# A change to a kernel

A Trainium2 kernel in Tile for eight cores. Each change is traced through the code before it is run; then its result is given, and at the end why.

## The inputs

From the reference program:

~~~python
kernel_name = 'mk_xattn_ffn_d1_seqx_r8_b92c80'
~~~

The reference program's inputs, by name, type and shape, before any split over the cores:

~~~text
x: bfloat16 [64, 64, 256]
ctx_2048: bfloat16 [64, 64, 256]
L0_xattn_Wq: bfloat16 [256, 256]
L0_xattn_Wk: bfloat16 [64, 256]
L0_xattn_Wv: bfloat16 [64, 256]
L0_xattn_Wfc: bfloat16 [256, 256]
L0_xattn_bfc: bfloat16 [256]
L0_ffn_gate_w: bfloat16 [8, 256]
L0_ffn_w1: bfloat16 [8, 256, 352]
L0_ffn_w2: bfloat16 [8, 176, 256]
L0_ffn_sw1: bfloat16 [176, 256]
L0_ffn_sw2: bfloat16 [176, 256]
L0_ffn_sw3: bfloat16 [256, 176]
~~~

## The kernel

This version passes the check below. Lines that stand in the diff are not repeated here, as marked.

~~~python
# ... lines 1 to 7 stand in the diff
BF16 = mybir.dt.bfloat16
U32 = mybir.dt.uint32
# ... lines 10 to 15 stand in the diff
    return {"x": sh, "ctx_2048": sh}
def kernel(tc, ins, outs):
# ... lines 18 to 42 stand in the diff
        ident = cp.tile([128, 128], BF16, name="ident")
        fc = cp.tile([128, 16], F32, name="fc")
        wq = wp.tile([128, 2, 256], BF16, name="wq")
        wkv = wp.tile([128, 256], BF16, name="wkv")
        wfc = wp.tile([128, 2, 256], BF16, name="wfc")
        bfc = cp.tile([128, 256], BF16, name="bfc")
        gw = wp.tile([8, 256], BF16, name="gw")
        swa = wp.tile([128, 2, 256], BF16, name="swa")
        swb = wp.tile([112, 256], BF16, name="swb")
# ... lines 52 to 336 stand in the diff
    n = 0
    for r in range(1, 8):
        s = logical_to_physical_core_id(base + r, arm.node_id_4)
        n += bin(get_dma_mask_from_physical(s, d)).count("1")
    return n
~~~

## The check

Each version is built for the chip and then run in the instruction-level simulator with its race detector on. The run must end, and the outputs must be finite and agree with the reference within bounds. A version can fail by a data race, a semaphore race, a deadlock, NaN or inf, wrong values, a read of memory that it has not written, or a refusal by the build. The simulator fills memory that was never written with NaN and refuses most reads of bytes that still belong to an earlier tile. Tile gives a tile its slot at its first write; tiles of one tag take their slots in the order in which the code first writes them, while other ready work may be reordered; a deadlock over slots is found when the kernel is built.

## Change 1, to the kernel above

~~~diff
--- before.py
+++ after.py
@@ -1,7 +1,7 @@
+import contextlib
 import numpy as np
 import ml_dtypes
 import concourse.bass as bass
-import concourse.tile as tile
 from concourse import mybir
 from concourse.libnrt import logical_to_physical_core_id, PhysicalAddress, get_dma_mask_from_physical
 F32 = mybir.dt.float32
@@ -10,6 +10,7 @@
 ALU = mybir.AluOpType
 ACT = mybir.ActivationFunctionType
 AX = mybir.AxisListType
+ENG = mybir.EngineType
 EPS = 1e-5
 def input_shard_spec():
     sh = (("core_a", "core_b", "hbm"), None, None)
@@ -18,25 +19,23 @@
     nc = tc.nc
     out = outs[0]
     V, S, T, G = nc.vector, nc.scalar, nc.tensor, nc.gpsimd
-    ident_np = np.eye(128, dtype=ml_dtypes.bfloat16)
     p = np.arange(128)
     f32c = np.zeros((128, 16), np.float32)
     for j in range(4):
         f32c[:, j] = ((p % 32) // 8 == j)
     f32c[:, 4:12] = np.arange(8)[None, :]
-    ident_d = nc.inline_tensor(ident_np, "ident_c")
+    ident_d = nc.inline_tensor(np.eye(128, dtype=ml_dtypes.bfloat16), "ident_c")
     f32c_d = nc.inline_tensor(f32c, "f32_c")
-    import contextlib
     with contextlib.ExitStack() as es:
         cp = es.enter_context(tc.tile_pool(name="cp", bufs=1))
         wp = es.enter_context(tc.tile_pool(name="wp", bufs=1))
         ap_ = es.enter_context(tc.tile_pool(name="ap", bufs=1))
         hp_ = es.enter_context(tc.tile_pool(name="hp", bufs=2))
         ps = es.enter_context(tc.tile_pool(name="ps", bufs=1, space=bass.MemoryType.PSUM))
-        def big(name):
-            return ps.tile([128, 2, 512], F32, name=name, tag="big", bufs=3)
-        def mm(name, shape=(128, 512), dt=F32):
-            return ps.tile(list(shape), dt, name=name, tag="mm", bufs=2)
+        def bs(name, shape=(128, 512), dt=F32):
+            return ps.tile(list(shape), dt, name=name, tag="s", bufs=6)
+        def bm(name, shape=(128, 512), dt=F32):
+            return ps.tile(list(shape), dt, name=name, tag="m", bufs=2)
         recv = [ap_.tile([128, 8, 256], BF16, name=f"recv{c}") for c in range(4)]
         xs = ap_.tile([128, 4, 256], BF16, name="xs")
         cs = ap_.tile([128, 4, 256], BF16, name="cs")
@@ -52,285 +51,478 @@
         sw3 = wp.tile([128, 2, 176], BF16, name="sw3")
         w1 = wp.tile([128, 8, 2, 352], BF16, name="w1")
         w2 = wp.tile([128, 11, 256], BF16, name="w2")
+        w1p = wp.tile([128, 2, 2, 11, 8, 16], BF16, name="w1p")
         xv = ins["x"].rearrange("(c b) s d -> (b s) c d", b=2)
         cv = ins["ctx_2048"].rearrange("(c b) s d -> (b s) c d", b=2)
-        nc.sync.dma_start(out=xs[:], in_=xv)
-        nc.scalar.dma_start(out=cs[:], in_=cv)
-        nc.sync.dma_start(out=wq[:], in_=ins["L0_xattn_Wq"].rearrange("(t p) i -> p t i", p=128))
+        es.enter_context(tc.manual_schedule(engines={ENG.PE, ENG.Activation, ENG.DVE, ENG.Pool, ENG.SP}))
+        nc.sync.dma_start(out=xs[:, 0, :], in_=xv[:, 0, :])
         nc.scalar.dma_start(out=ident[:], in_=ident_d[:, :])
+        nc.scalar.dma_start(out=cs[:, 0, :], in_=cv[:, 0, :])
         nc.sync.dma_start(out=wkv[0:64, :], in_=ins["L0_xattn_Wk"][:, :])
         nc.sync.dma_start(out=wkv[64:128, :], in_=ins["L0_xattn_Wv"][:, :])
+        nc.scalar.dma_start(out=wq[:], in_=ins["L0_xattn_Wq"].rearrange("(t p) i -> p t i", p=128))
+        nc.sync.dma_start(out=xs[:, 1, :], in_=xv[:, 1, :])
+        nc.scalar.dma_start(out=cs[:, 1, :], in_=cv[:, 1, :])
+        nc.sync.dma_start(out=xs[:, 2:4, :], in_=xv[:, 2:4, :])
+        nc.sync.dma_start(out=cs[:, 2:4, :], in_=cv[:, 2:4, :])
+        nc.sync.dma_start(out=wfc[:], in_=ins["L0_xattn_Wfc"].rearrange("(t p) i -> p t i", p=128))
+        S.preload_act_table(ACT.Exp)
         nc.gpsimd.dma_start(out=fc[:], in_=f32c_d[:, :])
-        nc.sync.dma_start(out=wfc[:], in_=ins["L0_xattn_Wfc"].rearrange("(t p) i -> p t i", p=128))
+        nc.gpsimd.dma_start(out=gw[:], in_=ins["L0_ffn_gate_w"][:, :])
         nc.gpsimd.dma_start(out=bfc[:], in_=ins["L0_xattn_bfc"][:].unsqueeze(0).broadcast_to([128, 256]))
-        nc.gpsimd.dma_start(out=gw[:], in_=ins["L0_ffn_gate_w"][:, :])
+        for e in range(0, 8, 2):
+            nc.sync.dma_start(out=w1[:, e:e + 2].rearrange("p e k n -> p (e k) n"),
+                              in_=ins["L0_ffn_w1"][e:e + 2].rearrange("e (k p) n -> p (e k) n", p=128))
+        nc.sync.dma_start(out=w2[:].rearrange("p t h -> p (t h)"),
+                          in_=ins["L0_ffn_w2"].rearrange("e (i t) h -> (e i) (t h)", t=11))
         nc.sync.dma_start(out=swa[:, 0, :], in_=ins["L0_ffn_sw1"][0:128, :])
         nc.sync.dma_start(out=swa[:, 1, :], in_=ins["L0_ffn_sw2"][0:128, :])
+        nc.sync.dma_start(out=sw3[:], in_=ins["L0_ffn_sw3"].rearrange("(t p) i -> p t i", p=128))
+        nhalf = cp.tile([128, 4], F32, name="nhalf")
+        avg = cp.tile([128, 128], BF16, name="avg")
+        nones = cp.tile([128, 128], BF16, name="nones")
+        G.memset(nhalf[:], -0.5)
+        vbd = ap_.tile([128, 8, 8, 2, 9], BF16, name="vbd")
+        G.memset(vbd[:], 0.0)
+        for jp in range(2):
+            G.memset(vbd[64 * jp:64 * jp + 64, :, :, jp, 8:9], 1.0)
+        G.memset(avg[:], 1.0 / 128)
+        G.memset(nones[:], -1.0)
         G.memset(swb[:], 0.0)
         nc.gpsimd.dma_start(out=swb[0:48, :], in_=ins["L0_ffn_sw1"][128:176, :])
         nc.gpsimd.dma_start(out=swb[64:112, :], in_=ins["L0_ffn_sw2"][128:176, :])
-        nc.sync.dma_start(out=sw3[:], in_=ins["L0_ffn_sw3"].rearrange("(t p) i -> p t i", p=128))
-        for e in range(8):
-            nc.sync.dma_start(out=w1[:, e], in_=ins["L0_ffn_w1"][e].rearrange("(t p) n -> p t n", p=128))
-            nc.sync.dma_start(
-                out=w2[16 * e:16 * e + 16],
-                in_=ins["L0_ffn_w2"][e].rearrange("(t i) h -> i t h", i=16))
-        w1p = wp.tile([128, 2, 2, 11, 8, 16], BF16, name="w1p")
-        for e in range(8):
-            for k in range(2):
-                G.tensor_copy(w1p[:, k, :, :, e, :], w1[:, e, k, :].rearrange("p (w t i) -> p w t i", w=2, t=11))
-        nhalf = cp.tile([128, 4], F32, name="nhalf")
-        ec = cp.tile([128, 4, 8], F32, name="ec")
-        G.memset(nhalf[:], -0.5)
-        G.memset(ec[:], float(np.e))
-        vbd = ap_.tile([128, 4, 8, 18], BF16, name="vbd")
-        G.memset(vbd[:], 0.0)
-        G.memset(vbd[0:64, :, :, 8:9], 1.0)
-        G.memset(vbd[64:128, :, :, 17:18], 1.0)
-        S.preload_act_table(ACT.Exp)
         with tc.collective(
             replica_groups=[list(range(8))], shared_outs=[r[:] for r in recv], sems=4
         ) as cc:
-            def layernorm(c, src, dst):
-                st = hp_.tile([128, 6], F32, name="st")
-                mv = hp_.tile([128, 2], F32, name="mv")
-                ve = hp_.tile([128, 1], F32, name="ve")
-                rs = hp_.tile([128, 1], F32, name="rs")
-                V.bn_stats(out=st[:], in_=src)
-                V.bn_aggr(out=mv[:], in_=st[:])
-                G.tensor_scalar_add(ve[:], mv[:, 1:2], EPS)
-                G.tensor_tensor(out=rs[:], in0=ve[:], in1=nhalf[:, 0:1], op=ALU.pow)
-                V.tensor_scalar(out=dst, in0=src, scalar1=mv[:, 0:1], scalar2=rs[:],
+            mv1 = ap_.tile([128, 4, 2], F32, name="mv1")
+            mv2 = ap_.tile([128, 4, 2], F32, name="mv2")
+            rs1 = ap_.tile([128, 4], F32, name="rs1")
+            rs2 = ap_.tile([128, 4], F32, name="rs2")
+            def stats(c0, c1, src, mv, rs):
+                for c in range(c0, c1):
+                    st = hp_.tile([128, 6], F32, name="st")
+                    V.bn_stats(out=st[:], in_=src[:, c, :])
+                    V.bn_aggr(out=mv[:, c, :], in_=st[:])
+                ve = hp_.tile([128, c1 - c0], F32, name="ve")
+                V.tensor_scalar_add(ve[:], mv[:, c0:c1, 1], EPS)
+                G.tensor_tensor(out=rs[:, c0:c1], in0=ve[:], in1=nhalf[:, 0:c1 - c0], op=ALU.pow)
+            def norm(c, src, dst, mv, rs):
+                V.tensor_scalar(out=dst[:, c, :], in0=src[:, c, :], scalar1=mv[:, c, 0:1], scalar2=rs[:, c:c + 1],
                                 op0=ALU.subtract, op1=ALU.mult)
-            def tr4(dst_aps, pieces, name, eng):
-                pt = mm(name, (128, 1024), BF16)
-                for (off, in_ap, k, m) in pieces:
-                    T.transpose(pt[0:m, off:off + k], in_ap, ident[0:k, 0:k])
-                for (dst, srcf) in dst_aps:
-                    if eng == "s":
-                        S.copy(dst, srcf(pt))
-                    else:
-                        V.tensor_copy(dst, srcf(pt))
             ctxT = ap_.tile([128, 2, 512], BF16, name="ctxT")
-            tr4([(ctxT[:], lambda pt: pt[:, 0:1024].rearrange("p (k t) -> p k t", k=2))],
-                [(k * 512 + c * 128, cs[:, c, k * 128:(k + 1) * 128], 128, 128)
-                 for c in range(4) for k in range(2)], "pctx", "s")
-            wqT = wp.tile([128, 2, 256], BF16, name="wqT")
-            tr4([(wqT[:], lambda pt: pt[:, 0:512].rearrange("p (k o) -> p k o", k=2))],
-                [(k * 256 + o * 128, wq[:, o, k * 128:(k + 1) * 128], 128, 128)
-                 for o in range(2) for k in range(2)], "pwq", "v")
+            kT = ap_.tile([128, 2, 512], BF16, name="kT")
+            km = ap_.tile([128, 2, 8, 4, 64], BF16, name="km")
+            xn = ap_.tile([128, 4, 256], BF16, name="xn")
+            xnT = ap_.tile([128, 2, 512], BF16, name="xnT")
+            xT = ap_.tile([128, 2, 512], BF16, name="xT")
+            qT = ap_.tile([128, 2, 512], BF16, name="qT")
             wkT = wp.tile([128, 2, 8, 4, 8], BF16, name="wkT")
             wvT = wp.tile([128, 2, 64], BF16, name="wvT")
-            pkv = mm("pkv", (128, 2, 128), BF16)
-            for k in range(2):
-                T.transpose(pkv[:, k, :], wkv[:, k * 128:(k + 1) * 128], ident[:])
-            for k in range(2):
-                V.tensor_copy(wkT[:, k], pkv[:, k, 0:64].rearrange("p (g d) -> p g d", g=8)
-                              .unsqueeze(2).broadcast_to([128, 8, 4, 8]))
-            V.tensor_copy(wvT[:], pkv[:, :, 64:128])
-            xn = ap_.tile([128, 4, 256], BF16, name="xn")
-            xnT = ap_.tile([128, 2, 512], BF16, name="xnT")
-            for c in range(4):
-                layernorm(c, xs[:, c, :], xn[:, c, :])
-            for h in range(2):
-                pt = mm(f"pxn", (128, 2, 256), BF16)
-                for c2 in range(2):
-                    c = 2 * h + c2
+            wqT = wp.tile([128, 2, 256], BF16, name="wqT")
+            def transp(pt, src, c0, c1):
+                for c in range(c0, c1):
                     for k in range(2):
-                        T.transpose(pt[:, k, c2 * 128:(c2 + 1) * 128], xn[:, c, k * 128:(k + 1) * 128], ident[:])
-                V.tensor_copy(xnT[:, :, h * 256:(h + 1) * 256], pt[:])
-            kT = ap_.tile([128, 2, 512], BF16, name="kT")
-            for t in range(2):
-                pk = mm("pk")
-                for k in range(2):
-                    T.matmul(pk[:], lhsT=wkT[:, k, 4 * t:4 * t + 4].rearrange("p a b c -> p (a b c)"),
-                             rhs=ctxT[:, k, :], start=(k == 0), stop=(k == 1))
-                S.copy(kT[:, t, :], pk[:])
-            pv = mm("pv", (128, 4, 64))
-            for c in range(4):
-                for k in range(2):
-                    T.matmul(pv[:, c, :], lhsT=ctxT[:, k, c * 128:(c + 1) * 128], rhs=wvT[:, k, :],
-                             start=(k == 0), stop=(k == 1))
-            for b in range(2):
-                V.tensor_copy(vbd[64 * b:64 * b + 64, :, :, 9 * b:9 * b + 8],
-                              pv[64 * b:64 * b + 64].rearrange("p c (g d) -> p c g d", g=8))
-            qT = ap_.tile([128, 2, 512], BF16, name="qT")
-            qm = ap_.tile([128, 2, 4, 512], BF16, name="qm")
-            for h in range(2):
-                pq = mm("pq", (128, 2, 256))
+                        T.transpose(pt[:, k, (c - c0) * 128:(c - c0 + 1) * 128],
+                                    src[:, c, k * 128:(k + 1) * 128], ident[:])
+            def ctx_t(c0, c1):
+                n = (c1 - c0) * 128
+                pt = bs("pctx", (128, 2, n), BF16)
+                transp(pt, cs, c0, c1)
+                S.copy(ctxT[:, :, c0 * 128:c1 * 128], pt[:])
+            def kproj(c0, c1):
+                n = (c1 - c0) * 128
+                sl = slice(c0 * 128, c1 * 128)
+                pk = bs("pk", (128, 2, n))
                 for t in range(2):
                     for k in range(2):
-                        T.matmul(pq[:, t, :], lhsT=wqT[:, k, t * 128:(t + 1) * 128],
-                                 rhs=xnT[:, k, h * 256:(h + 1) * 256], start=(k == 0), stop=(k == 1))
-                S.copy(qT[:, :, h * 256:(h + 1) * 256], pq[:])
-                for j in range(4):
-                    for t in range(2):
-                        eng = V if t == 0 else G
-                        eng.tensor_scalar_mul(qm[:, t, j, h * 256:(h + 1) * 256],
-                                              qT[:, t, h * 256:(h + 1) * 256], fc[:, j:j + 1])
-            xb = ap_.tile([128, 4, 256], F32, name="xb")
-            G.tensor_tensor(out=xb[:], in0=xs[:], in1=bfc[:].unsqueeze(1).broadcast_to([128, 4, 256]), op=ALU.add)
-            wfcT = wp.tile([128, 2, 256], BF16, name="wfcT")
-            wfp = wp.tile([128, 2, 2, 128], BF16, name="wfp")
-            for o in range(2):
-                G.tensor_copy(wfp[:, o].rearrange("p h (a d) -> p h a d", d=8),
-                              wfc[:, o].rearrange("p (a h d) -> p h a d", h=2, d=8))
-            tr4([(wfcT[:], lambda pt: pt[:, 0:512].rearrange("p (k o) -> p k o", k=2))],
-                [(h * 256 + o * 128, wfp[:, o, h, :], 128, 128)
-                 for o in range(2) for h in range(2)], "pwfc", "v")
+                        T.matmul(pk[:, t, :], lhsT=wkT[:, k, 4 * t:4 * t + 4].rearrange("p a b c -> p (a b c)"),
+                                 rhs=ctxT[:, k, sl], start=(k == 0), stop=(k == 1))
+                S.copy(kT[:, :, sl], pk[:])
+                nb = 2 * (c1 - c0)
+                for t in range(2):
+                    for j in range(4):
+                        V.tensor_scalar_mul(km[:, t, 2 * c0:2 * c1, j, :],
+                                            kT[:, t, sl].rearrange("p (b q) -> p b q", b=nb), fc[:, j:j + 1])
+            def vproj(c0, c1):
+                nb = 2 * (c1 - c0)
+                pv = bs("pv", (128, nb, 64))
+                for b in range(nb):
+                    tok = c0 * 128 + b * 64
+                    for jp in range(2):
+                        for k in range(2):
+                            T.matmul(pv[64 * jp:64 * jp + 64, b, :], lhsT=ctxT[:, k, tok:tok + 64],
+                                     rhs=wvT[:, k, :], start=(k == 0), stop=(k == 1))
+                for jp in range(2):
+                    V.tensor_copy(vbd[64 * jp:64 * jp + 64, 2 * c0:2 * c1, :, jp, 0:8],
+                                  pv[64 * jp:64 * jp + 64].rearrange("p b (g d) -> p b g d", g=8))
+            def xn_t(c0, c1):
+                n = (c1 - c0) * 128
+                pt = bs("pxn", (128, 2, n), BF16)
+                transp(pt, xn, c0, c1)
+                V.tensor_copy(xnT[:, :, c0 * 128:c1 * 128], pt[:])
+            def qproj(c0, c1):
+                n = (c1 - c0) * 128
+                sl = slice(c0 * 128, c1 * 128)
+                pq = bs("pq", (128, 2, n))
+                for t in range(2):
+                    for k in range(2):
+                        T.matmul(pq[:, t, :], lhsT=wqT[:, k, t * 128:(t + 1) * 128], rhs=xnT[:, k, sl],
+                                 start=(k == 0), stop=(k == 1))
+                S.copy(qT[:, :, sl], pq[:])
+            def x_t(c0, c1, eng):
+                n = (c1 - c0) * 128
+                pt = bm("pxT", (128, 2, n), BF16)
+                transp(pt, xs, c0, c1)
+                eng(xT[:, :, c0 * 128:c1 * 128], pt[:])
             isq = 1.0 / float(np.sqrt(8.0))
+            PT = ap_.tile([128, 4, 4, 2, 2, 2, 64], BF16, name="PT")
+            rec = ap_.tile([128, 4, 32], F32, name="rec")
             x2 = ap_.tile([128, 4, 256], F32, name="x2")
             x2n = ap_.tile([128, 4, 256], BF16, name="x2n")
             x2nT = ap_.tile([128, 2, 512], BF16, name="x2nT")
-            for c in range(4):
-                PT = hp_.tile([128, 4, 2, 4, 64], BF16, name="PT")
-                for half in range(2):
-                    sc = big("sc")
-                    scv = sc[:].rearrange("p r (t j q) -> p r t j q", t=2, j=4)
-                    for t in range(2):
-                        for rr in range(2):
-                            r = 2 * half + rr
-                            for b in range(2):
+            tl = ap_.tile([128, 4, 8], F32, name="tl")
+            wfcT = wp.tile([128, 2, 256], BF16, name="wfcT")
+            gT = wp.tile([128, 2, 8], BF16, name="gT")
+            bfcT = wp.tile([128, 2, 128], BF16, name="bfcT")
+            gwh = wp.tile([128, 2, 8], BF16, name="gwh")
+            gwl = wp.tile([128, 2, 8], BF16, name="gwl")
+            sgn = wp.tile([128, 8], F32, name="sgn")
+            sc = {}
+            def scores(units):
+                for u in units:
+                    sc[u] = bs("sc", (128, 2, 2, 2, 64))
+                for t in range(2):
+                    for jh in range(2):
+                        for b in range(2):
+                            for u in units:
+                                c, r = divmod(u, 4)
                                 tok = c * 128 + b * 64
-                                T.matmul(scv[64 * b:64 * b + 64, rr, t],
-                                         lhsT=kT[32 * r:32 * r + 32, t, tok:tok + 64],
-                                         rhs=qm[32 * r:32 * r + 32, t, :, tok:tok + 64],
-                                         start=True, stop=True)
-                    S.activation(PT[:, 2 * half:2 * half + 2].rearrange("p r t j q -> p r (t j q)"), sc[:], ACT.Exp, scale=isq)
-                po = mm("po", (128, 8, 2, 2, 9))
+                                T.matmul(sc[u][:, t, jh, b, :],
+                                         lhsT=km[32 * r:32 * r + 32, t, 2 * c + b, 2 * jh:2 * jh + 2, :].rearrange("p j q -> p (j q)"),
+                                         rhs=qT[32 * r:32 * r + 32, t, tok:tok + 64], start=True, stop=True)
+            def exps(units):
+                for u in units:
+                    c, r = divmod(u, 4)
+                    S.activation(PT[:, c, r].rearrange("p t jh b q -> p (t jh b q)"),
+                                 sc[u][:].rearrange("p t jh b q -> p (t jh b q)"), ACT.Exp, scale=isq)
+            st_ = {}
+            def pvs(c):
+                po = bm("po", (128, 8, 2, 2, 9))
                 for g in range(8):
                     for jh in range(2):
-                        T.matmul(po[:, g, jh],
-                                 lhsT=PT[:, g % 4, g // 4, 2 * jh:2 * jh + 2, :].rearrange("p j q -> p (j q)"),
-                                 rhs=vbd[:, c, g, :], start=True, stop=True)
-                rec = hp_.tile([128, 16, 2], F32, name="rec")
-                pov = po[:].rearrange("p g jh b e -> p (g jh) b e")
-                V.reciprocal(rec[:], pov[:, :, :, 8])
-                ao = hp_.tile([128, 2, 16, 8], BF16, name="ao")
-                V.tensor_tensor(out=ao[:].rearrange("p b a d -> p a b d"), in0=pov[:, :, :, 0:8],
-                                in1=rec[:].unsqueeze(3).broadcast_to([128, 16, 2, 8]), op=ALU.mult)
-                pa = mm("pa", (128, 2, 128), BF16)
-                for b in range(2):
-                    T.transpose(pa[:, b, :], ao[:, b].rearrange("p a d -> p (a d)"), ident[:])
-                aT = hp_.tile([128, 2, 2, 64], BF16, name="aT")
-                V.tensor_copy(aT[:].rearrange("p h b q -> p b h q"),
-                              pa[:].rearrange("p b (h q) -> p b h q", h=2))
-                px = mm("px", (128, 256))
-                for h in range(2):
-                    T.matmul(px[:], lhsT=aT[:, h].rearrange("p b q -> p (b q)"), rhs=wfcT[:, h, :],
-                             start=(h == 0), stop=(h == 1))
-                V.tensor_tensor(out=x2[:, c, :], in0=px[:], in1=xb[:, c, :], op=ALU.add)
-                layernorm(c, x2[:, c, :], x2n[:, c, :])
-                p2 = mm("p2", (128, 2, 128), BF16)
-                for k in range(2):
-                    T.transpose(p2[:, k, :], x2n[:, c, k * 128:(k + 1) * 128], ident[:])
-                V.tensor_copy(x2nT[:, :, c * 128:(c + 1) * 128], p2[:])
-            gT = wp.tile([128, 2, 8], BF16, name="gT")
+                        for b in range(2):
+                            T.matmul(po[64 * b:64 * b + 64, g, jh], lhsT=PT[:, c, g % 4, g // 4, jh, b, :],
+                                     rhs=vbd[:, 2 * c + b, g], start=True, stop=True)
+                pov = po[:].rearrange("p g jh jp e -> p (g jh jp) e")
+                V.reciprocal(rec[:, c, :], pov[:, :, 8])
+                ao = hp_.tile([128, 32, 8], BF16, name="ao")
+                V.tensor_tensor(out=ao[:], in0=pov[:, :, 0:8],
+                                in1=rec[:, c, :].unsqueeze(2).broadcast_to([128, 32, 8]), op=ALU.mult)
+                st_[c] = ao
+            def tail1(c, eng):
+                ao = st_[c]
+                pa = bm("pa", (128, 2, 128), BF16)
+                for k in range(2):
+                    T.transpose(pa[:, k, :], ao[:, 16 * k:16 * k + 16].rearrange("p a d -> p (a d)"), ident[:])
+                aT = hp_.tile([128, 2, 128], BF16, name="aT")
+                eng(aT[:], pa[:])
+                px = bm("px", (128, 264))
+                T.matmul(px[:, 0:256], lhsT=avg[:], rhs=bfc[:], start=True, stop=False)
+                for k in range(2):
+                    T.matmul(px[:, 0:256], lhsT=aT[:, k, :], rhs=wfcT[:, k, :], start=False, stop=(k == 1))
+                sl = slice(c * 128, (c + 1) * 128)
+                for k in range(2):
+                    T.matmul(px[:, 256:264], lhsT=xT[:, k, sl], rhs=gT[:, k, :], start=(k == 0), stop=False)
+                for k in range(2):
+                    T.matmul(px[:, 256:264], lhsT=bfcT[:, k, :], rhs=gT[:, k, :], start=False, stop=False)
+                for k in range(2):
+                    T.matmul(px[:, 256:264], lhsT=aT[:, k, :], rhs=gwl[:, k, :], start=False, stop=False)
+                for k in range(2):
+                    T.matmul(px[:, 256:264], lhsT=aT[:, k, :], rhs=gwh[:, k, :], start=False, stop=(k == 1))
+                V.tensor_tensor(out=x2[:, c, :], in0=px[:, 0:256], in1=xs[:, c, :], op=ALU.add)
+                stats(c, c + 1, x2, mv2, rs2)
+                V.scalar_tensor_tensor(out=tl[:, c, :], in0=sgn[:], scalar=mv2[:, c, 0:1], in1=px[:, 256:264],
+                                       op0=ALU.mult, op1=ALU.add)
+                norm(c, x2, x2n, mv2, rs2)
+            def tail2(c, eng):
+                p2 = bm("p2", (128, 2, 128), BF16)
+                transp(p2, x2n, c, c + 1)
+                eng(x2nT[:, :, c * 128:(c + 1) * 128], p2[:])
+            mx = ap_.tile([128, 4, 8], F32, name="mx")
+            ix = ap_.tile([128, 4, 8], U32, name="ix")
+            dd = ap_.tile([128, 4, 8], F32, name="dd")
+            th = ap_.tile([128, 4, 8], F32, name="th")
+            ee = ap_.tile([128, 4, 8], F32, name="ee")
+            zz = ap_.tile([128, 4], F32, name="zz")
+            tt = ap_.tile([128, 4], F32, name="tt")
+            ixf = ap_.tile([128, 4, 2], F32, name="ixf")
+            oh = ap_.tile([128, 2, 4, 8], F32, name="oh")
+            cw = ap_.tile([128, 4, 8], F32, name="cw")
+            cwx = ap_.tile([128, 4, 8, 16], BF16, name="cwx")
+            cwb = ap_.tile([128, 512], BF16, name="cwb")
+            def router1(c0, c1):
+                n = c1 - c0
+                cl = slice(c0, c1)
+                for c in range(c0, c1):
+                    V.max(mx[:, c, :], tl[:, c, :])
+                    V.max_index(ix[:, c, :], mx[:, c, :], tl[:, c, :])
+                V.tensor_tensor(out=dd[:, cl], in0=mx[:, cl], in1=mx[:, cl, 0:1].broadcast_to([128, n, 8]),
+                                op=ALU.subtract)
+                V.tensor_tensor(out=dd[:, cl], in0=dd[:, cl], in1=rs2[:, cl].unsqueeze(2).broadcast_to([128, n, 8]),
+                                op=ALU.mult)
+                S.activation(th[:, cl], dd[:, cl], ACT.Tanh, scale=0.5)
+                V.tensor_copy(ixf[:, cl], ix[:, cl, 0:2])
+                for k in range(2):
+                    V.tensor_tensor(out=oh[:, k, cl], in0=ixf[:, cl, k:k + 1].broadcast_to([128, n, 8]),
+                                    in1=fc[:, 4:12].unsqueeze(1).broadcast_to([128, n, 8]), op=ALU.is_equal)
+            def router2(c0, c1):
+                n = c1 - c0
+                cl = slice(c0, c1)
+                V.tensor_scalar(out=ee[:, cl], in0=th[:, cl], scalar1=-1.0, scalar2=1.0, op0=ALU.mult, op1=ALU.add)
+                V.reciprocal(ee[:, cl], ee[:, cl])
+                V.scalar_tensor_tensor(out=ee[:, cl], in0=th[:, cl], scalar=1.0, in1=ee[:, cl],
+                                       op0=ALU.add, op1=ALU.mult)
+                V.tensor_reduce(zz[:, cl], ee[:, cl], axis=AX.X, op=ALU.add)
+                V.tensor_tensor(out=tt[:, cl], in0=ee[:, cl, 0], in1=ee[:, cl, 1], op=ALU.add)
+                V.scalar_tensor_tensor(out=tt[:, cl], in0=zz[:, cl], scalar=1e-20, in1=tt[:, cl],
+                                       op0=ALU.mult, op1=ALU.add)
+                V.reciprocal(tt[:, cl], tt[:, cl])
+                for k in range(2):
+                    V.tensor_tensor(out=oh[:, k, cl], in0=oh[:, k, cl], in1=ee[:, cl, k:k + 1].broadcast_to([128, n, 8]),
+                                    op=ALU.mult)
+                V.tensor_tensor(out=cw[:, cl], in0=oh[:, 0, cl], in1=oh[:, 1, cl], op=ALU.add)
+                for c in range(c0, c1):
+                    V.tensor_scalar_mul(cwx[:, c], cw[:, c].unsqueeze(2).broadcast_to([128, 8, 16]), tt[:, c:c + 1])
+                pcw = bm("pcw", (128, n * 128), BF16)
+                for c in range(c0, c1):
+                    T.transpose(pcw[:, (c - c0) * 128:(c - c0 + 1) * 128], cwx[:, c].rearrange("p e i -> p (e i)"), ident[:])
+                S.copy(cwb[:, c0 * 128:c1 * 128], pcw[:])
+            hT = ap_.tile([128, 13, 512], BF16, name="hT")
             swaT = wp.tile([128, 2, 2, 128], BF16, name="swaT")
             swbT = wp.tile([128, 2, 112], BF16, name="swbT")
             sw3aT = wp.tile([128, 256], BF16, name="sw3aT")
-            sw3bT = wp.tile([48, 256], BF16, name="sw3bT")
-            tr4([(gT[:], lambda pt: pt[:, 0:16].rearrange("p (k o) -> p k o", k=2)),
-                 (swbT[:], lambda pt: pt[:, 128:128 + 224].rearrange("p (k o) -> p k o", k=2))],
-                [(k * 8, gw[:, k * 128:(k + 1) * 128], 8, 128) for k in range(2)]
-                + [(128 + k * 112, swb[:, k * 128:(k + 1) * 128], 112, 128) for k in range(2)], "pw1", "v")
-            tr4([(swaT[:], lambda pt: pt[:, 0:512].rearrange("p (w k o) -> p w k o", w=2, k=2))],
-                [(w * 256 + k * 128, swa[:, w, k * 128:(k + 1) * 128], 128, 128)
-                 for w in range(2) for k in range(2)], "pw2", "v")
-            tr4([(sw3aT[:], lambda pt: pt[:, 0:256]), (sw3bT[:], lambda pt: pt[0:48, 256:512])],
-                [(t * 128, sw3[:, t, 0:128], 128, 128) for t in range(2)]
-                + [(256 + t * 128, sw3[:, t, 128:176], 128, 48) for t in range(2)], "pw3", "v")
-            pl = mm("pl", (128, 4, 8))
-            for c in range(4):
-                for k in range(2):
-                    T.matmul(pl[:, c, :], lhsT=x2nT[:, k, c * 128:(c + 1) * 128], rhs=gT[:, k, :],
-                             start=(k == 0), stop=(k == 1))
-            lg = ap_.tile([128, 4, 8], F32, name="lg")
-            mx = ap_.tile([128, 4, 8], F32, name="mx")
-            ix = ap_.tile([128, 4, 8], U32, name="ix")
-            dd = ap_.tile([128, 4, 8], F32, name="dd")
-            ee = ap_.tile([128, 4, 8], F32, name="ee")
-            zz = ap_.tile([128, 4], F32, name="zz")
-            tt = ap_.tile([128, 4], F32, name="tt")
-            rr_ = ap_.tile([128, 4], F32, name="rr_")
-            ixf = ap_.tile([128, 4, 2], F32, name="ixf")
-            wt = ap_.tile([128, 4, 2], F32, name="wt")
-            oh = ap_.tile([128, 2, 4, 8], F32, name="oh")
-            V.tensor_copy(lg[:], pl[:])
-            for c in range(4):
-                V.max(mx[:, c, :], lg[:, c, :])
-            for c in range(4):
-                V.max_index(ix[:, c, :], mx[:, c, :], lg[:, c, :])
-            V.tensor_tensor(out=dd[:], in0=mx[:], in1=mx[:, :, 0:1].broadcast_to([128, 4, 8]), op=ALU.subtract)
-            G.tensor_tensor(out=ee[:], in0=ec[:], in1=dd[:], op=ALU.pow)
-            V.tensor_copy(ixf[:], ix[:, :, 0:2])
-            for k in range(2):
-                V.tensor_tensor(out=oh[:, k], in0=ixf[:, :, k:k + 1].broadcast_to([128, 4, 8]),
-                                in1=fc[:, 4:12].unsqueeze(1).broadcast_to([128, 4, 8]), op=ALU.is_equal)
-            V.tensor_reduce(zz[:], ee[:], axis=AX.X, op=ALU.add)
-            V.tensor_tensor(out=tt[:], in0=ee[:, :, 0], in1=ee[:, :, 1], op=ALU.add)
-            V.scalar_tensor_tensor(out=tt[:], in0=zz[:], scalar=1e-20, in1=tt[:], op0=ALU.mult, op1=ALU.add)
-            V.reciprocal(rr_[:], tt[:])
-            V.tensor_tensor(out=wt[:], in0=ee[:, :, 0:2], in1=rr_[:].unsqueeze(2).broadcast_to([128, 4, 2]), op=ALU.mult)
-            for k in range(2):
-                V.tensor_tensor(out=oh[:, k], in0=oh[:, k], in1=wt[:, :, k:k + 1].broadcast_to([128, 4, 8]), op=ALU.mult)
-            cw = ap_.tile([128, 4, 8], F32, name="cw")
-            V.tensor_tensor(out=cw[:], in0=oh[:, 0], in1=oh[:, 1], op=ALU.add)
-            cwx = ap_.tile([128, 4, 8, 16], BF16, name="cwx")
-            V.tensor_copy(cwx[:], cw[:].unsqueeze(3).broadcast_to([128, 4, 8, 16]))
-            pcw = mm("pcw", (128, 512), BF16)
-            for c in range(4):
-                T.transpose(pcw[:, c * 128:(c + 1) * 128], cwx[:, c].rearrange("p e i -> p (e i)"), ident[:])
-            cwb = ap_.tile([128, 512], BF16, name="cwb")
-            V.tensor_copy(cwb[:], pcw[:])
-            hT = ap_.tile([128, 13, 512], BF16, name="hT")
-            gu = big("gu")
-            for w in range(2):
-                for k in range(2):
-                    T.matmul(gu[:, w, :], lhsT=swaT[:, w, k, :], rhs=x2nT[:, k, :], start=(k == 0), stop=(k == 1))
-            sg = hp_.tile([128, 512], BF16, name="sg", bufs=3)
-            S.activation(sg[:], gu[:, 0, :], ACT.Silu)
-            V.tensor_tensor(out=hT[:, 11, :], in0=sg[:], in1=gu[:, 1, :], op=ALU.mult)
-            gu = big("gu")
-            for k in range(2):
-                T.matmul(gu[0:112, 0, :], lhsT=swbT[:, k, :], rhs=x2nT[:, k, :], start=(k == 0), stop=(k == 1))
-            sg = hp_.tile([128, 512], BF16, name="sg", bufs=3)
-            S.activation(sg[0:48, :], gu[0:48, 0, :], ACT.Silu)
-            V.tensor_tensor(out=hT[0:48, 12, :], in0=sg[0:48, :], in1=gu[64:112, 0, :], op=ALU.mult)
-            for t in range(11):
-                gu = big("gu")
+            sw3bT = wp.tile([128, 256], BF16, name="sw3bT")
+            def up_mm(dst, t, w, sl):
+                for k in range(2):
+                    if t < 11:
+                        l = w1p[:, k, w, t].rearrange("p e i -> p (e i)")
+                    else:
+                        l = swaT[:, w, k, :]
+                    T.matmul(dst, lhsT=l, rhs=x2nT[:, k, sl], start=(k == 0), stop=(k == 1))
+            def up(ts, c0, c1, pool_mul):
+                n = (c1 - c0) * 128
+                nt = len(ts)
+                sl = slice(c0 * 128, c1 * 128)
+                gu = bs("gu", (128, 2, nt, n))
+                if ts == [12]:
+                    for k in range(2):
+                        T.matmul(gu[0:112, 0, 0, :], lhsT=swbT[:, k, :], rhs=x2nT[:, k, sl], start=(k == 0), stop=(k == 1))
+                    sg = hp_.tile([128, nt, n], BF16, name="sg", bufs=4)
+                    S.activation(sg[0:48], gu[0:48, 0], ACT.Silu)
+                    V.tensor_tensor(out=hT[0:48, 12, sl], in0=sg[0:48, 0], in1=gu[64:112, 0, 0], op=ALU.mult)
+                    return
                 for w in range(2):
-                    for k in range(2):
-                        T.matmul(gu[:, w, :], lhsT=w1p[:, k, w, t].rearrange("p e i -> p (e i)"),
-                                 rhs=x2nT[:, k, :], start=(k == 0), stop=(k == 1))
-                sg = hp_.tile([128, 512], BF16, name="sg", bufs=3)
-                S.activation(sg[:], gu[:, 0, :], ACT.Silu)
-                hu = hp_.tile([128, 512], BF16, name="hu", bufs=3)
-                V.tensor_tensor(out=hu[:], in0=sg[:], in1=gu[:, 1, :], op=ALU.mult)
-                G.tensor_tensor(out=hT[:, t, :], in0=hu[:], in1=cwb[:], op=ALU.mult)
+                    for i, t in enumerate(ts):
+                        up_mm(gu[:, w, i, :], t, w, sl)
+                sg = hp_.tile([128, nt, n], BF16, name="sg", bufs=4)
+                S.activation(sg[:], gu[:, 0], ACT.Silu)
+                if ts[0] >= 11:
+                    V.tensor_tensor(out=hT[:, ts[0], sl].unsqueeze(1), in0=sg[:], in1=gu[:, 1], op=ALU.mult)
+                    return
+                hu = hp_.tile([128, nt, n], BF16, name="hu", bufs=4)
+                V.tensor_tensor(out=hu[:], in0=sg[:], in1=gu[:, 1], op=ALU.mult)
+                eng = G if pool_mul else V
+                eng.tensor_tensor(out=hT[:, ts[0]:ts[0] + nt, sl], in0=hu[:],
+                                  in1=cwb[:, sl].unsqueeze(1).broadcast_to([128, nt, n]), op=ALU.mult)
+            def down(py, ci, c, t, first, last):
+                sl = slice(c * 128, (c + 1) * 128)
+                r = w2[:, t, :] if t < 11 else (sw3aT[:] if t == 11 else sw3bT[:])
+                T.matmul(py[:, ci, :], lhsT=hT[:, t, sl], rhs=r, start=first, stop=last)
             ov = out.rearrange("(r c b) s d -> c (b s) r d", r=8, c=4)
-            for c in range(4):
-                py = mm("py", (128, 256))
-                sl = slice(c * 128, (c + 1) * 128)
-                T.matmul(py[:], lhsT=hT[:, 11, sl], rhs=sw3aT[:], start=True, stop=False)
-                T.matmul(py[:], lhsT=hT[0:48, 12, sl], rhs=sw3bT[:], start=False, stop=False)
-                for t in range(11):
-                    T.matmul(py[:], lhsT=hT[:, t, sl], rhs=w2[:, t, :], start=False, stop=(t == 10))
-                yo = hp_.tile([128, 256], BF16, name="yo", bufs=4)
-                V.tensor_tensor(out=yo[:], in0=py[:], in1=x2[:, c, :], op=ALU.add)
-                for arm in tc.SwitchCoreId([mybir.EngineType.Pool, mybir.EngineType.SP], n=256):
+            def send(py, ci, c):
+                V.tensor_tensor(out=recv[c][:, 0, :], in0=py[:, ci, :], in1=x2[:, c, :], op=ALU.add)
+                for arm in tc.SwitchCoreId([ENG.Pool, ENG.SP], n=256):
                     rank = arm.logical % 8
                     if rank == 0:
-                        nc.gpsimd.tensor_copy(recv[c][:, 0, :], yo[:])
-                        cc.wait_entry_barrier(synchronizes=[recv[c][:]])
+                        if c == 0:
+                            cc.wait_entry_barrier(synchronizes=[r[:] for r in recv])
                         cc.wait_inc(cc.sems[c], inc_total(arm), acquire=[recv[c][:]])
                         nc.sync.dma_start(out=ov[c], in_=recv[c][:])
                     else:
                         dst = PhysicalAddress.from_phys(
                             logical_to_physical_core_id(arm.logical - rank, arm.node_id_4), node_id=arm.node_id_4)
-                        cc.remote_dma(recv[c][:, rank, :], yo[:], remote_sem=cc.sems[c],
+                        cc.remote_dma(recv[c][:, rank, :], recv[c][:, 0, :], remote_sem=cc.sems[c],
                                       pid=dst.pnc, routing_id=dst.rid,
                                       dma_engine_mask=get_dma_mask_from_physical(arm.pa.phys, dst.phys))
+            def w1_perm(e, k):
+                G.tensor_copy(w1p[:, k, :, :, e, :],
+                              w1[:, e, k, :].rearrange("p (w i t) -> p w t i", w=2, t=11))
+            G.memset(hT[:, 12, :], 0.0)
+            G.memset(sw3bT[:], 0.0)
+            pkv = bm("pkv", (128, 2, 128), BF16)
+            stats(0, 1, xs, mv1, rs1)
+            ctx_t(0, 1)
+            for k in range(2):
+                T.transpose(pkv[:, k, :], wkv[:, k * 128:(k + 1) * 128], ident[:])
+            for k in range(2):
+                V.tensor_copy(wkT[:, k], pkv[:, k, 0:64].rearrange("p (g d) -> p g d", g=8)
+                              .unsqueeze(2).broadcast_to([128, 8, 4, 8]))
+            norm(0, xs, xn, mv1, rs1)
+            pwq = bm("pwq", (128, 2, 256), BF16)
+            for o in range(2):
+                for k in range(2):
+                    T.transpose(pwq[:, k, o * 128:(o + 1) * 128], wq[:, o, k * 128:(k + 1) * 128], ident[:])
+            S.copy(wqT[:], pwq[:])
+            xn_t(0, 1)
+            kproj(0, 1)
+            qproj(0, 1)
+            V.tensor_copy(wvT[:], pkv[:, :, 64:128])
+            scores([0, 1, 2, 3])
+            stats(1, 2, xs, mv1, rs1)
+            ctx_t(1, 2)
+            norm(1, xs, xn, mv1, rs1)
+            xn_t(1, 2)
+            kproj(1, 2)
+            qproj(1, 2)
+            exps([0, 1])
+            vproj(0, 1)
+            scores([4, 5])
+            exps([2, 3])
+            stats(2, 4, xs, mv1, rs1)
+            ctx_t(2, 4)
+            norm(2, xs, xn, mv1, rs1)
+            norm(3, xs, xn, mv1, rs1)
+            w1_perm(0, 0)
+            w1_perm(0, 1)
+            pwf = bm("pwf", (128, 2, 256), BF16)
+            for o in range(2):
+                for k in range(2):
+                    T.transpose(pwf[:, k, o * 128:(o + 1) * 128], wfc[:, o, k * 128:(k + 1) * 128], ident[:])
+            V.tensor_copy(wfcT[:], pwf[:])
+            x_t(0, 2, V.tensor_copy)
+            pg = bm("pg", (128, 2, 8 + 128), BF16)
+            for k in range(2):
+                T.transpose(pg[:, k, 0:8], gw[:, k * 128:(k + 1) * 128], ident[0:8, 0:8])
+            for k in range(2):
+                T.transpose(pg[:, k, 8:136], bfc[:, k * 128:(k + 1) * 128], ident[:])
+            V.tensor_copy(gT[:], pg[:, :, 0:8])
+            V.tensor_copy(bfcT[:], pg[:, :, 8:136])
+            pgw = bm("pgw", (128, 3, 8))
+            for k in range(2):
+                for o in range(2):
+                    T.matmul(pgw[:, k, :], lhsT=wfc[:, o, k * 128:(k + 1) * 128], rhs=gT[:, o, :],
+                             start=(o == 0), stop=(o == 1))
+            for k in range(2):
+                T.matmul(pgw[:, 2, :], lhsT=nones[:], rhs=gT[:, k, :], start=(k == 0), stop=(k == 1))
+            V.tensor_copy(gwh[:], pgw[:, 0:2, :])
+            V.tensor_tensor(out=gwl[:], in0=pgw[:, 0:2, :], in1=gwh[:], op=ALU.subtract)
+            V.tensor_copy(sgn[:], pgw[:, 2, :])
+            xn_t(2, 4)
+            exps([4])
+            kproj(2, 4)
+            qproj(2, 4)
+            exps([5])
+            pvs(0)
+            vproj(1, 2)
+            scores([6, 7, 8, 9])
+            exps([6, 7])
+            tail1(0, V.tensor_copy)
+            pvs(1)
+            for e in (0, 1):
+                for k in range(2):
+                    if e:
+                        w1_perm(e, k)
+            vproj(2, 4)
+            exps([8, 9])
+            scores([10, 11, 12, 13])
+            tail1(1, V.tensor_copy)
+            for e in (2, 3):
+                for k in range(2):
+                    w1_perm(e, k)
+            tail2(0, S.copy)
+            exps([10, 11])
+            pvs(2)
+            router1(0, 2)
+            scores([14, 15])
+            tail2(1, S.copy)
+            exps([12, 13, 14, 15])
+            S.preload_act_table(ACT.Silu)
+            router2(0, 2)
+            for e in (4, 5, 6, 7):
+                for k in range(2):
+                    w1_perm(e, k)
+            A = (0, 2)
+            up([0], *A, True)
+            x_t(2, 4, S.copy)
+            up([1], *A, True)
+            pvs(3)
+            up([2], *A, True)
+            tail1(2, S.copy)
+            up([3], *A, True)
+            up([4], *A, True)
+            tail2(2, S.copy)
+            up([5], *A, True)
+            tail1(3, S.copy)
+            pw1 = bm("pw1", (128, 512), BF16)
+            for w in range(2):
+                for k in range(2):
+                    T.transpose(pw1[:, w * 256 + k * 128:w * 256 + k * 128 + 128], swa[:, w, k * 128:(k + 1) * 128], ident[:])
+            S.copy(swaT[:].rearrange("p w k o -> p (w k o)"), pw1[:])
+            up([6], *A, True)
+            tail2(3, S.copy)
+            pw2 = bm("pw2", (128, 2, 112), BF16)
+            for k in range(2):
+                T.transpose(pw2[:, k, :], swb[:, k * 128:(k + 1) * 128], ident[0:112, 0:112])
+            S.copy(swbT[:], pw2[:])
+            up([7], *A, True)
+            router1(2, 4)
+            pw3 = bm("pw3", (128, 2, 256), BF16)
+            for t in range(2):
+                T.transpose(pw3[:, 0, t * 128:(t + 1) * 128], sw3[:, t, 0:128], ident[:])
+                T.transpose(pw3[0:48, 1, t * 128:(t + 1) * 128], sw3[:, t, 128:176], ident[:])
+            S.copy(sw3aT[:], pw3[:, 0, :])
+            S.copy(sw3bT[0:48], pw3[0:48, 1, :])
+            up([8], *A, True)
+            router2(2, 4)
+            up([9], *A, False)
+            up([10], *A, False)
+            up([11], *A, False)
+            up([12], *A, False)
+            pyA = bm("pyA", (128, 2, 256))
+            order = list(range(13))
+            B = (2, 3)
+            C = (3, 4)
+            pairs = [[0, 1], [2, 3], [4, 5], [6, 7], [8, 9], [10], [11], [12]]
+            dn = [(ci, t) for ci in range(2) for t in order]
+            di = 0
+            for i, pr in enumerate(pairs):
+                up(pr, *B, i in (0, 2))
+                for _ in range(4):
+                    if di < len(dn):
+                        ci, t = dn[di]
+                        down(pyA, ci, ci, t, t == 0, t == 12)
+                        if t == 12:
+                            send(pyA, ci, ci)
+                        di += 1
+            while di < len(dn):
+                ci, t = dn[di]
+                down(pyA, ci, ci, t, t == 0, t == 12)
+                if t == 12:
+                    send(pyA, ci, ci)
+                di += 1
+            pyB = bm("pyB", (128, 1, 256))
+            dn = order[:]
+            for i, pr in enumerate(pairs):
+                up(pr, *C, i in (0, 2))
+                for _ in range(2):
+                    if dn:
+                        t = dn.pop(0)
+                        down(pyB, 0, 2, t, t == 0, t == 12)
+            send(pyB, 0, 2)
+            pyC = bm("pyC", (128, 1, 256))
+            for t in order:
+                down(pyC, 0, 3, t, t == 0, t == 12)
+            send(pyC, 0, 3)
 def inc_total(arm):
     base = arm.logical - arm.logical % 8
     d = logical_to_physical_core_id(base, arm.node_id_4)
~~~

### Trace

1. The diff, in order.
   - Imports and `ENG`.
   - PSUM pool tags become `"s"` (6) and `"m"` (2).
   - New tile `w1p`; input DMAs are split and reordered; `w1`/`w2` use new rearranges.
   - `tc.manual_schedule` covers five engines.
   - New `avg`, `nones`, and an 8-batch `vbd`.
   - The attention mask moves from q to k (`km`).
   - Scores get one PSUM tile per (chunk, r).
   - Router logits come from `px[:, 256:264]`, and exp is rebuilt from Tanh.
   - The FFN is split into token ranges A, B and C.
   - `send` writes `recv[c][:, 0, :]` on every core, and `wait_entry_barrier` is called only at `c == 0`.

2. PSUM space. The largest tiles are `sc` (2·2·2·64 = 512 fp32), `gu` (2·1·256 or 2·2·128 = 512), `pk`/`pq` (2·256 = 512) and `pyA` (2·256 = 512), each 2 KiB, one bank. `px` holds 264 fp32 and `po` holds 288. Six plus two slots make eight banks, exactly the PSUM.

3. Can tag `"s"` jam when program order is fixed? After `scores([0,1,2,3])` four slots are held. `pctx`, `pxn`, `pk` and `pq` of chunk 1 pass through the other two, each evacuated by a copy written before the next but one. `exps([0, 1])` frees two, `pv` passes, and `scores([4, 5])` brings the held count back to four. `exps([2, 3])` leaves 4 and 5 until their exps. Then 6..9 are held; 8 and 9 are released before `scores([10, 11, 12, 13])`. Last, 10 and 11 are released before 14 and 15. No point holds more than six, and every release stands earlier in program order than the write needing it.

4. Tag `"m"`. `pkv` stays live until `V.tensor_copy(wvT[:], pkv[:, :, 64:128])`; only `pwq` is written between, so two. `pwf`, `pxT`, `pg`, `pgw`, `po`, `pa`, `px`, `p2` and `pcw` are each consumed before the next but one. `pyA` overlaps no other `"m"` tile until its sends. In `hp_`, `ao` has two slots: `pvs(3)` precedes `tail1(2)`, so ao(2) and ao(3) are both live, which fits. No cycle appears.

5. Do row tiles collide in a bank? Scores use `km[32 * r:32 * r + 32, ...]`, so row tile r varies with u. The Trainium skill's PSUM page says different row tiles may not access one bank at once. Each `sc[u]` has its own tile with one r for all eight matmuls; units 6..9 use r = 2, 3, 0, 1 in four tiles. Slot reuse passes through the `S.activation` read. `po` and `pv` use K = 128 and differ only in column tile (64·b, 64·jp), which that page permits.

6. Do accumulation groups clear one another? In `px`, the 0:256 group ends before `start=(k == 0)` on 256:264, and the clear removes bits, not data. In `pv`, `pk`, `gu` and `pgw` both parts of each group run back to back. In `pyA`, `dn` lists all thirteen t for ci = 0 before ci = 1, so the second start comes after the first group ended. The read of `py[:, 0, :]` shares a bank with ci = 1 writes, and both are accesses to one tracked tile, so bank dependencies order them.

7. Attention indices. `wkT` repeats each kv head four times, so partition 32a+8j+d of `kT[:, t]` is head 4t+a. `qT` at the same partition is query head 4(4t+a)+j. Masking k by `fc[:, j]` keeps one j. The score partition is 64·jp+key, and `vbd` rows 64·jp hold values in column block jp with a one at index 8. For g = 5, `PT[:, c, 1, 1, jh, b, :]` is r = 1, t = 1, right. The output index 4g+2jh+jp is the natural head order, so the unpermuted `wfcT` fits.

8. FFN layout. `w1_perm` splits columns as `(w i t)`, hidden index i·11+t. `w2` is loaded with `e (i t) h -> (e i) (t h)`, the same split: partition 16e+i. Strides merge (16·11 = 176; 2·128 = 256). w1_perm calls cover e = 0 (the early pair), 1 (behind `if e`), 2–3 and 4–7, all ahead of `up([0], *A, True)`.

9. Router algebra. x2 = x + bfc + a·Wfcᵀ. `avg` at 1/128 over 128 equal rows gives bfc. The logit part sums `xT`, `bfcT`, and `aT` with `gwl` and `gwh`, where `pgw[:, k]` is Wfcᵀg. `sgn` is −Σg, so `tl` is (x2 − mean)·g; the positive `rs2` leaves the top two unchanged and is applied in `dd`. (1+th)/(1−th) with th = tanh(dd/2) is exp(dd); dd ≤ 0 keeps the denominator in [1, 2], so no inf.

10. Unwritten bytes? `down` at t = 12 now reads all 128 partitions of `hT[:, 12]` and `sw3bT`. `G.memset(hT[:, 12, :], 0.0)` and `G.memset(sw3bT[:], 0.0)` precede the 48-row writes. `gu[0:112]` covers both reads, 0:48 and 64:112. `vbd` is zeroed, then given ones, then values. `xT` chunks 2 and 3 come from `x_t(2, 4, S.copy)` before `tail1(2)`. `x2nT` and `cwb` for chunks 2 and 3 are written before the first B `up`. pyB reads chunk 2 after B; pyC reads chunk 3 after C.

11. Operand legality. Pool operations touch only SBUF (`ve`, `nhalf`, `w1`, `hu`, `cwb`). VectorE instructions with PSUM take one PSUM tensor: `pgw` with `gwh`, `px` with `xs`, `sgn` with `px`, `sg` with `gu`. `nhalf[:, 0:c1 - c0]` needs at most 2 of 4 columns. New plain DMAs have 128-partition shapes and few descriptors.

12. Exchange. Does the DVE write to `recv[c][:, 0, :]` race with arrivals? Ranks 1..7 write only `recv[c][:, rank, :]` on rank 0, disjoint from row 0. On other ranks nothing arrives, and the remote DMA reads row 0 after a tracked write. On rank 0 the single barrier names every `recv` and runs at c = 0, ahead of the `send` calls for c = 1..3. `wait_inc` uses one semaphore per c, each once. Rank 0 may stall Pool before its C multiplications, but peers do not await those, so no loop. The internals of the barrier call are not printed.

13. Weighing. No failing line was found. The riskiest new access is the DVE write into the shared `recv` outside the switch; the disjoint row closes it. Next is slot order under the manual schedule, closed by the counts of steps 3 and 4. The forecast is a pass.

Verdict before the run: it passes the check (chance of passing: 77 in 100).

### Result

The version passed the check.

## Why change 1 passed

A near version read memory that it had not written, or went out of bounds:

~~~text
concourse.bass_interp.WorkerFailure: Worker process crashed during simulation: 1 (exit code 1), 2 (exit code 1), 3 (exit code 1), 4 (exit code 1), 5 (exit code 1), 6 (exit code 1), 7 (exit code 1), 8 (exit code 1)
Worker 1 raised RuntimeError: Attempt to read data for sbuf tensor xT_178 (id: 38) accessed memory that's uninitialized
(The other workers' errors are in this exception's `raised`, and on stderr.)
~~~

From that version to this one:

~~~diff
--- before.py
+++ after.py
@@ -454,4 +454,5 @@
             A = (0, 2)
             up([0], *A, True)
+            x_t(2, 4, S.copy)
             up([1], *A, True)
             pvs(3)
~~~

It holds. `xT` is new in this change and is filled in two halves, far apart in the program: `x_t(0, 2, V.tensor_copy)` early, `x_t(2, 4, S.copy)` between `up([0], *A, True)` and `up([1], *A, True)`. Each `tail1(c)` reads `lhsT=xT[:, k, sl]` with `sl = slice(c * 128, (c + 1) * 128)`. So `tail1(0)` and `tail1(1)` use columns 0 to 255, `tail1(2)` columns 256 to 383 and `tail1(3)` columns 384 to 511. The late `x_t` stands after `pvs(2)` and before `tail1(2, S.copy)`, so both later slices are written before they are read.

The near version differs by that one line. There only columns 0 to 255 of `xT` are ever written, and its run stopped with "xT_178 ... accessed memory that's uninitialized". The message names the tile, not the reader; `xT` is read only in `tail1`, so the first read of unwritten columns in the code is the logit matmul in `tail1(2)`. Tile's dependency tracking cannot help, since no write exists to order the read after.

The deciding rule is the check's own, repeated by the message: bytes must be written before they are read. The one-line comparison pins the cause. What the same omission would do on a chip was not run.

The trace in hindsight. Step 10 decided it: "`xT` chunks 2 and 3 come from `x_t(2, 4, S.copy)` before `tail1(2)`" is exactly the line whose absence failed the near version. One detail of step 1 is false: `w1p` is not a new tile, since the diff removes the same declaration lower down and only moves it up; nothing later rests on that. In step 12, a stall of Pool on rank 0 cannot come from `cc.wait_inc`, which by default only declares the expected count and holds no engine: later accesses to `recv[c]` wait for it, and the C multiplications do not touch that buffer. Step 13 ranked the `recv` write and slot order as riskiest, while the demonstrated break was `xT`, which step 10 had closed. Step 12 rested partly on the barrier call's internals, which are not printed. The pass settles for the simulator the slot counts of steps 3 and 4, the accumulation groups of step 6 and the exchange of step 12. It does not settle the chip's behaviour on PSUM row tiles.

To carry over. When a rewrite fills one tile by several calls over column ranges scattered through a hand-ordered program, list the ranges written and match them to each reader's slice, confirming every range is written before its first read.
